# A change to a kernel

A Trainium2 kernel in raw Bass for eight cores. Each change is traced through the code before it is run; then its result is given, and at the end why.

## The inputs

The reference program's inputs, by name, type and shape, before any split over the cores:

~~~text
L0_attn_x: float32 [32, 256, 128]
L0_attn_W_in: float32 [128, 512]
L0_attn_conv_w: float32 [256, 4]
L0_attn_conv_b: float32 [256]
L0_attn_W_x: float32 [256, 96]
L0_attn_W_dt: float32 [64, 256]
L0_attn_b_dt: float32 [256]
L0_attn_A_log: float32 [256, 16]
L0_attn_D: float32 [256]
L0_attn_W_out: float32 [256, 128]
L0_ffn_wqkv: float32 [2, 128, 1536]
L0_ffn_q_scale: float32 [2, 64]
L0_ffn_k_scale: float32 [2, 64]
L0_ffn_wo: float32 [2, 512, 128]
L0_ffn_ln_g: float32 [2, 128]
L0_ffn_ln_b: float32 [2, 128]
L0_ffn_w1: float32 [2, 128, 682]
L0_ffn_b1: float32 [2, 682]
L0_ffn_w2: float32 [2, 341, 128]
L0_ffn_b2: float32 [2, 128]
L0_c: float32 [32, 128]
L0_wmod: float32 [128, 768]
~~~

## The kernel

This version passes the check below. Parts that the changes do not touch are left out, as marked.

~~~python
import math
from contextlib import ExitStack
import numpy as np
from concourse import mybir
FP32 = mybir.dt.float32
BF16 = mybir.dt.bfloat16
FP32R = mybir.dt.float32r
ALU = mybir.AluOpType
ACT = mybir.ActivationFunctionType
AX = mybir.AxisListType
CORES = 8
ALL_BATCH, SEQ, DIM = 32, 256, 128
BATCH = ALL_BATCH // CORES
INNER = 256
HALVES = INNER // 128
STATE = 16
TAPS = 4
# ... lines 18 to 26 left out
TOK = 2 * SEQ
# ... lines 28 to 63 left out
def after(eng, sem, count):
    if count > 0:
        eng.wait_ge(sem, count)
# ... lines 67 to 70 left out
def block_kernel(nc, a, out):
    ctx = ExitStack()
    with ctx:
        def sb(name, shape, dt=FP32):
            return ctx.enter_context(nc.sbuf_tensor(name, shape, dt))
        def sem(name):
            return ctx.enter_context(nc.semaphore(name))
# ... lines 78 to 84 left out
        conv_w = sb("conv_w", [128, HALVES, TAPS])
        conv_b = sb("conv_b", [128, HALVES])
# ... lines 87 to 105 left out
        xf = sb("xf", [128, BATCH * SEQ])
        hf = [sb(f"hf{i}", [128, BATCH * SEQ], FP32R) for i in range(2)]
        low_banks = [ctx.enter_context(nc.psum_tensor(f"bank{i}", [128, 512], FP32)) for i in range(2)]
        dbu = ctx.enter_context(nc.psum_tensor("dbu", [128, HALVES, TOK], FP32))
        high_banks = [ctx.enter_context(nc.psum_tensor(f"bank{i}", [128, 512], FP32)) for i in range(4, 8)]
        psum = low_banks + [dbu[:, k, :] for k in range(HALVES)] + high_banks
        s_ident, s_center, s_cond, s_wmod, s_win = [sem(f"s_{n}") for n in "ident center cond wmod win".split()]
        s_w = sem("s_w")
        s_late = sem("s_late")
        s_cast = sem("s_cast")
# ... lines 116 to 121 stand in the diff
        s_set_dve = sem("s_set_dve")
        s_set_pool = sem("s_set_pool")
        s_x = [[sem(f"s_x{i}{h}") for h in range(2)] for i in range(PAIRS)]
        s_out = [sem("s_out0"), sem("s_out1")]
        SET_DVE = 13
        x_rows = a["x"].rearrange("b s d -> (b s) d")
        out_rows = out.rearrange("b s d -> (b s) d")
        m_ctx = ExitStack()
        def msb(name, shape, dt=FP32):
            return m_ctx.enter_context(nc.sbuf_tensor(name, shape, dt))
        us = [msb(f"us{i}", [128, HALVES, TOK]) for i in range(2)]
        sr = [msb(f"sr{i}", [128, HALVES, TOK]) for i in range(2)]
# ... lines 134 to 137 left out
        def esb(name, shape, dt=FP32):
            return e_ctx.enter_context(nc.sbuf_tensor(name, shape, dt))
        xin = [esb(f"xin{i}", [128, 4, DIM]) for i in range(PAIRS)]
        xs = esb("xs", [128, TOK])
        sq = esb("sq", [128, TOK])
        rstd = esb("rstd", [128, TOK])
        h_mod = esb("h_mod", [128, TOK])
        rope = esb("rope", [128, 2, 4, DH])
        qks = esb("qks", [128, DEPTH, 2, DH])
        cond = esb("cond", [BATCH, DIM])
        wmod = esb("wmod", [128, 6 * DIM])
        condT = esb("condT", [128, BATCH])
# ... lines 150 to 155 stand in the diff
        cv = esb("cv", [128, HALVES, 2, SEQ])
        dr_rest = esb("dr_rest", [96, TOK])
        dr, rest = dr_rest[0:RANK, :], dr_rest[64:96, :]
        sp_abs = esb("sp_abs", [128, HALVES, TOK])
        sp_ln = esb("sp_ln", [128, HALVES, TOK])
        sel_row = esb("sel_row", [96, 32])
        parts, delta, du = [], [], []
        for i in range(PAIRS):
            if i == LAST:
                sel = esb("sel", [96, 32, 128], BF16)
            parts.append(esb(f"parts{i}", [96, TOK], BF16))
            delta.append(esb(f"delta{i}", [128, HALVES, TOK]))
            du.append(esb(f"du{i}", [128, HALVES, TOK]))
        dA = [esb(f"dA{i}", [128, HALVES, 2, SEQ]) for i in range(2)]
        hst = [esb(f"hst{i}", [128, HALVES, TOK]) for i in range(RING)]
        cs = [esb(f"cs{i}", [128, TOK]) for i in range(2)]
        WLOADS = [
            (conv_w[:, :, :], a["conv_w"].rearrange("(h p) k -> p h k", p=128)),
            (conv_b[:, :], a["conv_b"].rearrange("(h p) -> p h", p=128)),
            (w_x[:, :, :], a["W_x"].rearrange("(h p) k -> p h k", p=128)),
            (w_dt[:, :], a["W_dt"]),
            (b_dt[:, :], a["b_dt"].rearrange("(h p) -> p h", p=128)),
            (a_neg[:, :, :], a["A_log"].rearrange("(h p) k -> p h k", p=128)),
            (skip_d[:, :], a["D"].rearrange("(h p) -> p h", p=128)),
            (w_out[:, :, :], a["W_out"].rearrange("(h p) k -> p h k", p=128)),
# ... lines 181 to 186 stand in the diff
            (w1_whole[0][:, :], a["w1"][0]),
            (wqkv_whole[1][:, :], a["wqkv"][1]),
            (w1_whole[1][:, :], a["w1"][1]),
            (wo[:, :, :, :], a["wo"].rearrange("l (k p) n -> p l k n", p=128)),
            (ln_g[:, :], a["ln_g"].rearrange("l p -> p l")),
            (ln_b[:, :], a["ln_b"].rearrange("l p -> p l")),
            (b2[:, :], a["b2"].rearrange("l p -> p l")),
            (w2[:, 0, 0:2, :], a["w2"][0, 0:256, :].rearrange("(k p) n -> p k n", p=128)),
            (w2[:, 1, 0:2, :], a["w2"][1, 0:256, :].rearrange("(k p) n -> p k n", p=128)),
# ... lines 196 to 204 left out
        ALL_W, ALL_LATE = 16 * len(WLOADS), 16 * len(LATE_LOADS)
        pA, pB = psum[0:2]
        bC, bB, yp = psum[4], psum[5], psum[6:8]
        (xT_done, xs_done, cen_done, sq_done, var_done, ln_done, rstd_done, hn_done, h_done,
         u_done, res_done, sr_done, cv0_done, us_done, xdbl_done, dr_done,
         hi_done, rest_done, mid_done, split_done, dt_done, abs_done, exp_done, spl_done, pos_done,
         delta_done, du_done) = [[sem(f"first_{n}"), sem(n)] for n in (
             "xT xs cen sq var ln rstd hn h u res sr cv0 us xdbl dr hi rest mid split dt abs "
             "exp spl pos delta du").split()]
        conv_step, cv_done = [[[sem(f"{first}{n}_half{k}") for k in range(HALVES)] for first in ("first_", "")]
                              for n in ("conv", "cv")]
        (bcB_done, bcC_done, dA_done, dBu_done, scan_done, cs_done, hc_done,
         y_done, yd_done, z_done, out_done, xn_done, x1_done, cen2_done, sq2_done, var2_done,
         ln2_done, rstd2_done, hn2_done, xf_done) = [sem(n) for n in (
             "bcB bcC dA dBu scan cs hc y yd z out xn x1 cen2 sq2 var2 ln2 rstd2 hn2 xf").split()]
# ... lines 220 to 224 left out
        hT = [[asb(f"hT{i}{n}", [128, SEQ], FP32R) for n in range(2)] for i in range(2)]
# ... lines 226 to 251 left out
        (ht_done, hl_done, qk_done, sqk_done, ss_done, ssm_done, lss_done, est_done, step_done, rn_done,
         rot_done, add_done, kn_done, tq_done, tk_done, qT_done, kT_done, v_done, vs_done, s_done, mx_done,
         nb_done, p_done, tp_done, pT_done, o_done, rd_done, on_done, to_done, oT_done, wo_done, xr_done,
         ac_done, asq_done, avar_done, aln_done, arstd_done, b1_done, ahf_done, hf_done, hfl_done) = [
             sem("a_" + n) for n in (
                 "ht hl qk sqk ss ssm lss est step rn rot add kn tq tk qT kT v vs s mx nb p tp pT o rd on to oT "
                 "wo xr ac asq avar aln arstd b1 ahf hf hfl").split()]
        (g_done, ge_done, mid_done_f, w2_done, xo_done, fo_done, fT_done, so_done) = [
            sem("f_" + n) for n in "g ge mid w2 xo fo fT so".split()]
        def tokens(buf, pair):
            return buf[:, pair * TOK:(pair + 1) * TOK]
        def rows_of(buf, e):
            at = (e % BATCH) * SEQ
            return buf[:, at:at + SEQ]
# ... lines 266 to 271 left out
        def head_banks(pair, half):
            return psum[6:8] if (pair, half) == (0, 1) else psum[0:2]
# ... lines 274 to 277 left out
        def seqs(buf):
            return buf.rearrange("p (b s) -> p b s", s=SEQ)
        @block.sync
        def _(sp):
# ... lines 282 to 287 left out
            sp.dma_start(w_in[:, :], a["W_in"]).then_inc(s_win, 16)
            with nc.allow_non_contiguous_dma(reason="short vectors put one element on a partition, once"):
                for dst, src in WLOADS:
                    sp.dma_start(dst, src).then_inc(s_w, 16)
                sp.dma_start(wqkv_whole[0][:, :], a["wqkv"][0]).then_inc(s_wqkv, 16)
                load_x(1, 1, slice(0, 4))
                for dst, src in LATE_LOADS:
                    sp.dma_start(dst, src).then_inc(s_late, 16)
# ... lines 296 to 303 left out
        def _(pool):
# ... lines 305 to 312 left out
            last.then_inc(s_set_pool, 1)
            pool.dma_start(mask[:, :, :], a["c_mask"].rearrange("p (t m) -> p t m", t=2)).then_inc(s_cast, 16)
            for k in range(2):
                pool.memset(center_of[k][:, :], 0.0).then_inc(s_set_pool, 1)
            pool.wait_ge(s_center, 16)
            pool.wait_ge(s_set_pool, 3)
            for k in range(2):
                rows = slice(64 * k, 64 * k + 64)
                pool.tensor_copy(center_of[k][rows, :], center[rows, :]).then_inc(s_set_pool, 1)
            pool.wait_ge(s_set_pool, 5)
# ... lines 323 to 334 left out
                pool.wait_ge(mid_done[h], f + 1)
                pool.tensor_tensor(parts[f][32:64, c], rest[:, c], parts[f][64:96, c],
                                   ALU.subtract).then_inc(split_done[h], 1)
                pool.wait_ge(split_done[h], f + 1)
            def head_du(f, h):
                c = cols_of(f, h)
                pool.wait_ge(delta_done[h], f * 2 + 2)
                pool.wait_ge(us_done[h], f * 2 + 2)
                pool.tensor_tensor(du[f][:, :, c], delta[f][:, :, c], us[f][:, :, c],
                                   ALU.mult).then_inc(du_done[h], 1)
# ... lines 345 to 350 stand in the diff
                scale_of = qks[:, layer, c, :]
                pool.tensor_tensor(tables[:, layer, :, 2 * c, :], rope[:, :, 2 * c, :],
                                   scale_of.unsqueeze(1).broadcast_to([128, 2, DH]), ALU.mult)
                for s in range(2):
                    o = 1 - s
                    last = pool.tensor_tensor(tables[:, layer, :, 2 * c + 1, s * half:(s + 1) * half],
                                              rope[:, :, 2 * c + 1, s * half:(s + 1) * half],
                                              scale_of[:, o * half:(o + 1) * half].unsqueeze(1)
                                              .broadcast_to([128, 2, half]), ALU.mult)
                last.then_inc(s_made, 1)
# ... lines 361 to 363 left out
            def weigh(pair, n):
# ... lines 365 to 368 left out
                pool.tensor_tensor(tile, tile, cs[n % 2][:, :].unsqueeze(1).broadcast_to([128, HALVES, TOK]),
                                   ALU.mult).then_inc(hc_done, 1)
            def low_part(k, whole, parts_of, layer):
                pool.wait_ge(s_hi, (1, 4, 4, 6)[k])
                hi, lo = [part[:, layer, :] for part in parts_of]
                pool.tensor_tensor(lo, whole[layer][:, :], hi.bitcast(FP32), ALU.subtract).then_inc(s_lo, 1)
            def first_sets():
                for k in range(2):
                    for n in range(2):
                        pool.memset(hT[k][n][:, 0:1].bitcast(FP32), 0.0)
                    pool.memset(vs[k][:, :, :, DH:DH + 1], 1.0).then_inc(s_set_pool, 1)
                pool.wait_ge(s_set_pool, 7)
            def shift_rest(e):
                if e < 2:
                    pool.wait_ge(hc_done, (2 * STATE - 2, 2 * STATE)[e])
                pool.wait_ge(ht_done, e + 1)
                after(pool, kn_done, 2 * e - 2)
                after(pool, v_done, 2 * e - 2)
                hi, lo = hT[e % 2]
                x = rows_of(xf, e)
                pool.tensor_tensor(lo[0:64, :], x[0:64, :], hi[0:64, :].bitcast(FP32), ALU.subtract)
                pool.tensor_tensor(lo[64:128, 1:SEQ], x[64:128, 0:SEQ - 1], hi[64:128, 1:SEQ].bitcast(FP32),
# ... lines 391 to 396 left out
            def newton(e, t):
                k = 2 * e + t
                pool.wait_ge(est_done, k + 1)
                pool.tensor_tensor(rn_step[t][:, :], rn_est[t][:, :], rn_est[t][:, :],
                                   ALU.mult).then_inc(step_done, 1)
                for n, other in enumerate((ssm[t], newton_a, newton_b)):
                    pool.wait_ge(step_done, 4 * k + n + 1)
                    pool.tensor_tensor(rn_step[t][:, :], rn_step[t][:, :], other[:, :],
                                       ALU.add if n == 2 else ALU.mult).then_inc(step_done, 1)
# ... lines 406 to 408 left out
                pool.tensor_tensor(rn[e % 2][t][:, :], rn_est[t][:, :], rn_step[t][:, :],
                                   ALU.mult).then_inc(rn_done, 1)
            def scale_key(e, t):
# ... lines 412 to 414 left out
                pool.tensor_tensor(
                    k3, k3, rn[e % 2][t][:, HEADS:].unsqueeze(2).broadcast_to([128, HEADS, DH]),
                    ALU.mult).then_inc(kn_done, 1)
            def norm_rest(e):
                pool.wait_ge(ahf_done, e + 1)
                pool.tensor_tensor(rows_of(hf[1], e), a_hf[:, :], rows_of(hf[0], e).bitcast(FP32),
                                   ALU.subtract).then_inc(hfl_done, 1)
            head_keep(0)
            head_delta(0, 0, 0)
            head_delta(0, 0, 1)
# ... lines 425 to 430 stand in the diff
            make_table(1, 1)
            weigh(0, 1)
            weigh(0, 2)
            weigh(0, 3)
            weigh(0, 4)
            weigh(0, 5)
            head_keep(1)
            weigh(0, 6)
            weigh(0, 7)
# ... lines 440 to 499 left out
        def _(act):
# ... lines 501 to 507 left out
            def decay(pair, n):
# ... lines 509 to 516 left out
                for k in range(HALVES):
                    last = act.activation(dA[r][:, k, :, 1:], seqs(delta[pair][:, k, :])[:, :, 1:],
                                          ACT.Exp, scale=a_neg[:, k, n:n + 1])
                last.then_inc(dA_done, 1)
            def keep_c(pair, n):
# ... lines 522 to 524 left out
                act.activation(cs[n % 2][:, :], bC[:, :], ACT.Copy).then_inc(cs_done, 1)
            def head_x(f, h):
# ... lines 527 to 530 left out
                act.activation(xs[:, c], head_banks(f, h)[0][:, c], ACT.Copy).then_inc(xs_done[h], 1)
            def head_square(f, h):
                c = cols_of(f, h)
                act.wait_ge(cen_done[h], f + 1)
                act.activation(sq[:, c], head_banks(f, h)[1][:, c], ACT.Square).then_inc(sq_done[h], 1)
            def head_rstd(f, h):
                c = cols_of(f, h)
                if f == 0:
                    act.wait_ge(s_set_pool, 1)
                act.wait_ge(var_done[h], f + 1)
                after(act, hn_done[1], f)
                act.activation(rstd[:, c], head_banks(f, h)[0][:, c], ACT.Ln, bias=eps[:, 0:1]).then_inc(ln_done[h], 1)
                act.wait_ge(ln_done[h], f + 1)
                act.activation(rstd[:, c], rstd[:, c], ACT.Exp, scale=-0.5).then_inc(rstd_done[h], 1)
            def head_modulate(f, h):
                act.wait_ge(hn_done[h], f + 1)
                for j in range(2):
                    c = slice(j * SEQ, (j + 1) * SEQ)
                    last = act.activation(h_mod[:, c], h_mod[:, c], ACT.Identity,
                                          scale=mod[:, 1, f * 2 + j:f * 2 + j + 1],
                                          bias=mod[:, 0, f * 2 + j:f * 2 + j + 1])
                last.then_inc(h_done[h], 1)
            def head_tap(f, h):
                act.wait_ge(s_w, ALL_W)
                for k in range(HALVES):
                    act.wait_ge(u_done[h], f * 2 + k + 1)
                    after(act, us_done[1], f * 2)
                    act.activation(cv[:, k, seqs_of(f, h), :], seqs(head_banks(f, h)[k][:, cols_of(f, h)]), ACT.Identity,
                                   scale=conv_w[:, k, TAPS - 1:TAPS], bias=conv_b[:, k:k + 1]).then_inc(cv0_done[h], 1)
            def head_gate(f, h):
                for k in range(HALVES):
                    act.wait_ge(res_done[h], f * 2 + k + 1)
                    after(act, z_done, f - 1)
                    act.activation(sr[f][:, k, cols_of(f, h)], res_banks(f, h)[k][:, cols_of(f, h)],
# ... lines 565 to 572 stand in the diff
                bank, c = head_banks(f, h)[0], cols_of(f, h)
                act.wait_ge(xdbl_done[h], f + 1)
                after(act, dt_done[1], 2 * f)
                act.activation(dr[:, c], bank[0:RANK, c], ACT.Copy).then_inc(dr_done[h], 1)
                after(act, bcC_done, (f - 1) * STATE)
                act.activation(parts[f][0:32, c], bank[RANK:RANK + 2 * STATE, c], ACT.Copy).then_inc(hi_done[h], 1)
            def head_softplus(f, h, channels):
                c = cols_of(f, h)
                after(act, dA_done, (f - 1) * STATE)
                after(act, du_done[1], f - 1)
                for k in channels if f or h else ():
                    bank = head_banks(f, h)[1 - k]
                    act.wait_ge(dt_done[h], f * 2 + k + 1)
                    after(act, spl_done[h], f * 2 - 1 + k)
                    act.activation(sp_abs[:, k, c], bank[:, c], ACT.Abs, bias=b_dt[:, k:k + 1]).then_inc(abs_done[h], 1)
                    if f == 0:
                        continue
                    act.activation(delta[f][:, k, c], bank[:, c], ACT.Relu, bias=b_dt[:, k:k + 1]
# ... lines 591 to 594 left out
                for k in channels:
                    act.wait_ge(exp_done[h], f * 2 + k + 1)
                    after(act, delta_done[1], f * 2)
                    act.activation(sp_ln[:, k, c], sp_abs[:, k, c], ACT.Ln, bias=1.0).then_inc(spl_done[h], 1)
            def tail_square(e):
                act.wait_ge(cen2_done, e + 1)
                after(act, xf_done, e)
                act.activation(sq2[:, :], tail_banks(e)[0][:, :], ACT.Square).then_inc(sq2_done, 1)
            def tail_rstd(e):
                act.wait_ge(var2_done, e + 1)
                after(act, hn2_done, e)
                act.activation(rstd2[:, :], tail_banks(e)[1][:, :], ACT.Ln, bias=eps[:, 0:1]).then_inc(ln2_done, 1)
                act.wait_ge(ln2_done, e + 1)
                act.activation(rstd2[:, :], rstd2[:, :], ACT.Exp, scale=-0.5).then_inc(rstd2_done, 1)
            def tail_modulate(e):
                act.wait_ge(hn2_done, e + 1)
                for j in range(2):
                    at = e * 2 + j
                    last = act.activation(xf[:, at * SEQ:(at + 1) * SEQ], sq2[:, j * SEQ:(j + 1) * SEQ], ACT.Identity,
                                          scale=mod[:, 4, at:at + 1], bias=mod[:, 3, at:at + 1])
                last.then_inc(xf_done, 1)
            def high_part(whole, parts_of, layer):
                if whole is w1_whole:
                    act.wait_ge(b1_done, 1)
                    act.activation(whole[layer][:, :], whole[layer][:, :], ACT.Copy,
                                   scale=ln_g[:, layer:layer + 1]).then_inc(s_hi, 1)
                    act.wait_ge(s_hi, 3 + 2 * layer)
                else:
# ... lines 623 to 628 stand in the diff
                act.activation(sqk[t][:, c * QKV:(c + 1) * QKV], front[c][:, :], ACT.Square).then_inc(sqk_done, 1)
            def norms(e, t):
                k = 2 * e + t
                act.wait_ge(ssm_done, k + 1)
                after(act, est_done, k - 1)
                act.activation(ln_ss[t][:, :], ssm[t][:, :], ACT.Ln, scale=2.0 ** SS_BITS).then_inc(lss_done, 1)
                act.wait_ge(lss_done, k + 1)
                after(act, rn_done, k - 1)
                act.activation(rn_est[t][:, :], ln_ss[t][:, :], ACT.Exp, scale=-0.5,
                               bias=rn_shift[:, 0:1]).then_inc(est_done, 1)
            def keep_turned(kept, e, t, bank):
                after(act, s_done, 4 * (e - 1))
                return act.activation(kept[e % 2][:, :, t * 128:(t + 1) * 128],
                                      bank[:, :].rearrange("p (k c) -> p k c", k=4), ACT.Copy)
# ... lines 643 to 648 left out
            def keep_v(e, t):
                if e == 0:
                    act.wait_ge(s_set_pool, 7)
# ... lines 652 to 655 left out
                act.activation(vs[e % 2][there, 1, :, 0:DH], v_tile[near, :, :], ACT.Copy)
                act.activation(vs[e % 2][:, 2 * t, :, 0:DH], v_tile, ACT.Copy).then_inc(vs_done, 1)
            def exps(e, t, hp):
# ... lines 659 to 661 left out
                for k in range(4):
                    h = 2 * k + hp
                    last = act.activation(pr[hp][:, k, :], sc[hp][:, k * 128:(k + 1) * 128], ACT.Exp,
                                          scale=rn[e % 2][t][:, h:h + 1], bias=nb[hp][:, k:k + 1])
                last.then_inc(p_done, 1)
            def keep_heads(e, t):
                act.wait_ge(to_done, 2 * e + t + 1)
                after(act, wo_done, e - 1)
                act.activation(oT[e % 2][:, :, t * 128:(t + 1) * 128],
                               tb[t][:, :].rearrange("p (k c) -> p k c", k=4), ACT.Copy).then_inc(oT_done, 1)
# ... lines 672 to 675 left out
            def norm_rstd(e):
                act.wait_ge(avar_done, e + 1)
                after(act, ahf_done, e)
                act.activation(a_rstd[:, :], op[0][:, 0:SEQ], ACT.Ln, bias=eps[:, 0:1]).then_inc(aln_done, 1)
                act.wait_ge(aln_done, e + 1)
                act.activation(a_rstd[:, :], a_rstd[:, :], ACT.Exp, scale=-0.5).then_inc(arstd_done, 1)
            def gelu_rows(u, j):
                m = HID_BLOCKS[j][1]
                k = u * 3 + j
                act.wait_ge(g_done, k + 1)
                after(act, mid_done_f, k - 1)
                act.activation(ge[k % 2][0:m, :], front[j % 2][0:m, 0:SEQ], ACT.Gelu,
                               bias=b1[0:m, u // BATCH, 1, j:j + 1]).then_inc(ge_done, 1)
            def keep_out(u):
                o = u - FIRST_OUT
                act.wait_ge(fT_done, o + 1)
                after(act, s_out[o % 2], 16 * (o // 2))
# ... lines 693 to 698 stand in the diff
            head_square(0, 0)
            head_x(0, 1)
            head_square(0, 1)
            head_rstd(0, 0)
            head_rstd(0, 1)
            act.preload_act_table_set("silu_and_others")
            head_tap(0, 0)
            head_tap(0, 1)
            head_silu(0, 0)
            head_gate(0, 0)
            head_silu(0, 1)
# ... lines 710 to 720 left out
            head_x(1, 1)
            decay(0, 2)
            keep_c(0, 2)
            head_square(1, 1)
            decay(0, 3)
            keep_c(0, 3)
            head_rstd(1, 1)
            decay(0, 4)
            keep_c(0, 4)
# ... lines 730 to 736 stand in the diff
            keep_c(0, 7)
# ... lines 738 to 745 stand in the diff
            head_rank(1, 1)
            decay(0, 10)
            keep_c(0, 10)
            head_softplus(1, 1, [0])
            decay(0, 11)
            keep_c(0, 11)
            head_softplus(1, 1, [1])
            decay(0, 12)
            keep_c(0, 12)
# ... lines 755 to 780 left out
            decay(1, 8)
            keep_c(1, 8)
            tail_square(0)
            decay(1, 9)
            keep_c(1, 9)
            decay(1, 10)
            keep_c(1, 10)
            tail_rstd(0)
            decay(1, 11)
            keep_c(1, 11)
# ... lines 791 to 802 stand in the diff
            squares(0, 1, 0)
            squares(0, 1, 1)
            keep_query(0, 0)
            keep_v(0, 0)
            tail_square(LAST)
            norms(0, 1)
            keep_key(0, 0)
            squares(1, 0, 0)
            keep_v(0, 1)
            tail_rstd(LAST)
# ... lines 813 to 870 left out
        def _(dve):
# ... lines 872 to 874 left out
            def head_norm(f, h):
# ... lines 876 to 880 left out
                dve.tensor_tensor(h_mod[:, c], head_banks(f, h)[1][:, c], rstd[:, c], ALU.mult).then_inc(hn_done[h], 1)
# ... lines 882 to 885 left out
                for j in range(sequences.start, sequences.stop):
                    c = slice(j * SEQ, (j + 1) * SEQ)
                    last = dve.tensor_scalar(h_mod[:, c], h_mod[:, c], scalar_of(1, f, j),
                                             scalar_of(0, f, j), ALU.mult, ALU.add)
                last.then_inc(h_done[h], 1)
            def head_conv(f, h, k, back):
                if back == 1:
                    dve.wait_ge(s_w, ALL_W)
                    dve.wait_ge(cv0_done[h], f * 2 + k + 1)
                else:
                    dve.wait_ge(conv_step[h][k], f * (TAPS - 2) + back - 1)
                at = seqs_of(f, h)
                tap = TAPS - 1 - back
                rows = cv[:, k, at, back:]
                u = seqs(head_banks(f, h)[k][:, cols_of(f, h)])[:, :, 0:SEQ - back]
                dve.scalar_tensor_tensor(rows, u, conv_w[:, k, tap:tap + 1], rows, ALU.mult, ALU.add
                                         ).then_inc((cv_done if back == TAPS - 1 else conv_step)[h][k], 1)
            def head_split(f, h):
                c = cols_of(f, h)
                bc = head_banks(f, h)[0][RANK:RANK + 2 * STATE, c]
# ... lines 906 to 914 left out
            def head_positive(h):
                c = cols_of(0, h)
                for k in range(HALVES):
                    bank = head_banks(0, h)[1 - k]
# ... lines 919 to 929 left out
            def head_du(f, h):
                c = cols_of(f, h)
                dve.wait_ge(delta_done[h], f * 2 + 2)
                dve.wait_ge(us_done[h], f * 2 + 2)
                dve.tensor_tensor(du[f][:, :, c], delta[f][:, :, c], us[f][:, :, c],
                                  ALU.mult).then_inc(du_done[h], 1)
            def product(pair, n):
# ... lines 937 to 939 left out
                if g == 0:
                    for h in range(2):
                        dve.wait_ge(sr_done[h], 2)
                dve.wait_ge(bcB_done, g + 1)
                after(dve, scan_done, g)
                dve.tensor_tensor(dbu[:, :, :], du[pair][:, :, :],
                                  bB[:, :].unsqueeze(1).broadcast_to([128, HALVES, TOK]),
                                  ALU.mult).then_inc(dBu_done, 1)
            def scan(pair, n):
# ... lines 949 to 952 left out
                dve.tensor_tensor_scan(hst[n % RING][:, :, :].rearrange("p k s -> p (k s)"),
                                       dA[n % 2][:, :, :, :].rearrange("p k b s -> p (k b s)"),
                                       dbu[:, :, :].rearrange("p k s -> p (k s)"),
                                       0.0, ALU.mult, ALU.add).then_inc(scan_done, 1)
# ... lines 957 to 964 left out
            def tail_gate(e):
                dve.wait_ge(y_done, e * STATE + STATE)
                after(dve, out_done, e)
                for k in range(HALVES):
                    last = dve.scalar_tensor_tensor(z[:, k, :], us[e][:, k, :], skip_d[:, k:k + 1],
                                                    yp[k][:, :], ALU.mult, ALU.add)
                last.then_inc(yd_done, 1)
                if e == LAST:
                    dve.wait_ge(yd_done, e + 1)
                    dve.tensor_tensor(z[:, :, :], z[:, :, :], sr[e][:, :, :], ALU.mult).then_inc(z_last, 1)
            def tail_residual(e):
                dve.wait_ge(out_done, e + 1)
                dve.wait_ge(x1_done, e + 1)
                for j in range(2):
                    cur = x1[:, e * TOK + j * SEQ:e * TOK + (j + 1) * SEQ]
                    last = dve.scalar_tensor_tensor(cur, tail_banks(e)[0][:, j * SEQ:(j + 1) * SEQ], scalar_of(2, e, j),
                                                    cur, ALU.mult, ALU.add)
                last.then_inc(xn_done, 1)
            def tail_norm(e):
                dve.wait_ge(rstd2_done, e + 1)
                dve.tensor_tensor(sq2[:, :], tail_banks(e)[0][:, :], rstd2[:, :], ALU.mult).then_inc(hn2_done, 1)
                if e < LAST:
                    return
                dve.wait_ge(hn2_done, e + 1)
                for j in range(2):
                    last = dve.tensor_scalar(xf[:, e * TOK + j * SEQ:e * TOK + (j + 1) * SEQ],
                                             sq2[:, j * SEQ:(j + 1) * SEQ], scalar_of(4, e, j),
                                             scalar_of(3, e, j), ALU.mult, ALU.add)
                last.then_inc(xf_done, 1)
            def shifted(dst, x):
# ... lines 995 to 1002 stand in the diff
                    dve.wait_ge(xo_done, e - BATCH + 1)
                after(dve, v_done, 2 * e - 2)
                shifted(hT[e % 2][0], rows_of(xf, e)).then_inc(ht_done, 1)
            def rotate(e, t, c):
                if e % BATCH == 0 and t == 0:
                    dve.wait_ge(s_made, 4 + 2 * (e // BATCH) + c)
                layer = e // BATCH
                dve.wait_ge(sqk_done, 4 * e + 2 * t + c + 1)
                after(dve, (tq_done, tk_done)[c], 2 * (e - 1) + t + 1)
                after(dve, add_done, 4 * (e - 1) + 2 * t + c + 1)
                src = front[c][:, :].rearrange("p (h d) -> p h d", h=HEADS)
                table = tables[:, layer, t, 2 * c, :].unsqueeze(1).broadcast_to([128, HEADS, DH])
                dve.tensor_tensor(rot_a[t][:, c, :].rearrange("p (h d) -> p h d", h=HEADS),
                                  src, table, ALU.mult)
                for s in range(2):
                    o = 1 - s
                    table = tables[:, layer, t, 2 * c + 1, s * half:(s + 1) * half]
                    last = dve.tensor_tensor(
                        rot_b[t][:, c, :].rearrange("p (h d) -> p h d", h=HEADS)[:, :, s * half:(s + 1) * half],
                        src[:, :, o * half:(o + 1) * half],
                        table.unsqueeze(1).broadcast_to([128, HEADS, half]), ALU.mult)
# ... lines 1024 to 1033 left out
            def maxima(e, t, hp):
# ... lines 1035 to 1042 left out
                dve.scalar_tensor_tensor(nb[hp][:, :], mx[hp][:, :], -1.0,
                                         rn[e % 2][t][:, hp:HEADS:2], ALU.mult, ALU.mult).then_inc(nb_done, 1)
# ... lines 1045 to 1050 left out
            def normalise(e, t, hp):
# ... lines 1052 to 1058 left out
                dve.tensor_tensor(
                    on[t][:, :].rearrange("p (k s d) -> p k s d", k=4, s=2)[:, :, hp, :],
                    o4[:, :, 0:DH], rd[hp][:, :].unsqueeze(2).broadcast_to([128, 4, DH]),
                    ALU.mult).then_inc(on_done, 1)
            def residual(e):
                dve.wait_ge(wo_done, e + 1)
                cur = rows_of(xf, e)
                dve.tensor_tensor(cur, op[0][:, 0:SEQ], cur, ALU.add).then_inc(xr_done, 1)
            def norm_out(e):
                dve.wait_ge(arstd_done, e + 1)
                after(dve, g_done, 3 * (e - BATCH) + 3)
                dve.tensor_tensor(rows_of(hf[0], e), op[1][:, 0:SEQ], a_rstd[:, :], ALU.mult).then_inc(hf_done, 1)
                after(dve, hfl_done, e)
                dve.tensor_tensor(a_hf[:, :], op[1][:, 0:SEQ], a_rstd[:, :], ALU.mult).then_inc(ahf_done, 1)
            def mid_rows(u, j):
# ... lines 1074 to 1077 left out
                dve.scalar_tensor_tensor(mid[j][0:m, :], front[j % 2][0:m, SEQ:2 * SEQ],
                                         b1[0:m, u // BATCH, 0, j:j + 1], ge[k % 2][0:m, :],
                                         ALU.add, ALU.mult).then_inc(mid_done_f, 1)
            def residual_out(u):
                layer, seq = divmod(u, BATCH)
                dve.wait_ge(w2_done, u * 3 + 3)
                dve.scalar_tensor_tensor(rows_of(xf, u), front[1][:, 0:SEQ], b2[:, layer:layer + 1],
                                         rows_of(xf, u), ALU.add, ALU.add).then_inc(xo_done, 1)
                if u >= FIRST_OUT:
                    dve.wait_ge(xo_done, u + 1)
                    after(dve, fT_done, u - FIRST_OUT)
                    dve.scalar_tensor_tensor(fo[:, :], rows_of(xf, u), mod[:, 5, seq:seq + 1],
                                             rows_of(x1, u), ALU.mult, ALU.add).then_inc(fo_done, 1)
# ... lines 1091 to 1095 left out
            def set_cond():
# ... lines 1097 to 1101 left out
                dve.tensor_tensor(condT[:, :], condT[:, :], psum[2][:, 0:BATCH], ALU.mult).then_inc(s_set_dve, 1)
            def select_rows():
                dve.wait_ge(s_made, 2)
                dve.tensor_copy(sel[:, :, :], sel_row[:, :].unsqueeze(2).broadcast_to([96, 32, 128])).then_inc(s_made, 1)
# ... lines 1106 to 1110 left out
            def mod_rest():
# ... lines 1112 to 1116 left out
                for n, k in enumerate((2, 5)):
                    dve.tensor_scalar(gate_abs[:, n, :], mod[:, k, :], -1.0, None, ALU.mult).then_inc(s_set_dve, 1)
                    dve.tensor_scalar(gate_sign[:, n, :], mod[:, k, :], 0.0, 2.0, ALU.is_ge, ALU.mult)
# ... lines 1120 to 1125 left out
                dve.scalar_tensor_tensor(mod[:, 2:6:3, :], gate_sign[:, :, :], -1.0, gate_abs[:, :, :],
                                         ALU.add, ALU.mult).then_inc(s_set_dve, 1)
            def negate_rates():
                dve.wait_ge(s_set_act, 2)
                dve.tensor_scalar(a_neg[:, :, :], a_neg[:, :, :], -1.0, None, ALU.mult).then_inc(s_set_dve, 1)
# ... lines 1131 to 1136 left out
            head_conv(0, 0, 0, 1)
            head_conv(0, 0, 1, 1)
            head_conv(0, 0, 0, 2)
            head_conv(0, 0, 1, 2)
            head_conv(0, 0, 0, 3)
            head_conv(0, 0, 1, 3)
            head_conv(0, 1, 0, 1)
            head_conv(0, 1, 1, 1)
            head_conv(0, 1, 0, 2)
            head_conv(0, 1, 1, 2)
            head_conv(0, 1, 0, 3)
            head_conv(0, 1, 1, 3)
# ... lines 1149 to 1157 left out
            scan(0, 0)
            product(0, 1)
            scan(0, 1)
            product(0, 2)
            scan(0, 2)
            product(0, 3)
            scan(0, 3)
            head_norm(1, 1)
            product(0, 4)
# ... lines 1167 to 1180 stand in the diff
            scan(0, 8)
            product(0, 9)
            scan(0, 9)
            head_split(1, 1)
            product(0, 10)
            scan(0, 10)
            product(0, 11)
            scan(0, 11)
            product(0, 12)
# ... lines 1190 to 1216 left out
            scan(1, 8)
            product(1, 9)
            scan(1, 9)
            product(1, 10)
            scan(1, 10)
            product(1, 11)
            scan(1, 11)
            tail_norm(0)
            product(1, 12)
# ... lines 1226 to 1232 stand in the diff
            scan(1, 15)
# ... lines 1234 to 1240 stand in the diff
            rotate(0, 1, 1)
            norm_sums(0, 1)
            rotate(1, 0, 0)
            maxima(0, 0, 0)
            tail_norm(LAST)
            maxima(0, 0, 1)
            shift_in(2)
            rotate(1, 0, 1)
            norm_sums(1, 0)
            rotate(1, 1, 0)
            maxima(0, 1, 0)
            for b in SLOTS:
# ... lines 1253 to 1282 left out
                if has(b + 3):
                    shift_in(b + 3)
# ... lines 1285 to 1296 left out
        def _(pe):
            def head_transpose(f, h):
# ... lines 1299 to 1303 left out
                for t in tiles:
                    last = pe.transpose(head_banks(f, h)[0][:, t * 128:(t + 1) * 128], xin[f][:, t, :], ident[:, :])
                last.then_inc(xT_done[h], 1)
            def head_center(f, h):
# ... lines 1308 to 1311 left out
                pe.matmul(head_banks(f, h)[1][:, c], center[:, :], xs[:, c], start=True, stop=True
                          ).then_inc(cen_done[h], 1)
            def head_var(f, h):
                c = cols_of(f, h)
                if f == 0:
                    pe.wait_ge(s_set_pool, 1)
                pe.wait_ge(sq_done[h], f + 1)
                pe.matmul(head_banks(f, h)[0][:, c], mean_w[:, :], sq[:, c], start=True, stop=True
                          ).then_inc(var_done[h], 1)
            def head_u(f, h):
                c = cols_of(f, h)
                if f == 0:
                    pe.wait_ge(s_win, 16)
                pe.wait_ge(h_done[h], f + 1)
# ... lines 1326 to 1336 stand in the diff
                c = cols_of(f, h)
                if f == 0:
                    pe.wait_ge(s_w, ALL_W)
                pe.wait_ge(us_done[h], f * 2 + 2)
                for k in range(HALVES):
                    last = pe.matmul(head_banks(f, h)[0][0:RANK + 2 * STATE, c], w_x[:, k, :], us[f][:, k, c],
                                     start=(k == 0), stop=(k == HALVES - 1))
                last.then_inc(xdbl_done[h], 1)
            def head_dt(f, h):
                c = cols_of(f, h)
                pe.wait_ge(dr_done[h], f + 1)
                after(pe, ln2_done, f - 1)
                pe.matmul(head_banks(f, h)[1][:, c], w_dt[:, 0:128], dr[:, c], start=True, stop=True
                          ).then_inc(dt_done[h], 1)
                pe.wait_ge(rest_done[h], f + 1)
                pe.matmul(head_banks(f, h)[0][:, c], w_dt[:, 128:256], dr[:, c], start=True, stop=True
                          ).then_inc(dt_done[h], 1)
# ... lines 1354 to 1366 left out
            def tail_var(e):
                if e + 1 < LAST:
                    pe.wait_ge(sr_done[1], 2 * e + 6)
# ... lines 1370 to 1373 left out
            def broadcast_b(pair, n):
# ... lines 1375 to 1377 left out
                if g == 0:
                    pe.wait_ge(split_done[0], 1)
                    pe.wait_ge(sr_done[1], 2)
# ... lines 1381 to 1390 left out
            def bias_rows():
                pe.wait_ge(s_late, ALL_LATE)
# ... lines 1393 to 1400 left out
            def reduce_state(pair, n):
                if n == 0:
                    after(pe, yd_done, pair)
# ... lines 1404 to 1413 left out
            def query_key(e, t, c):
                pe.wait_ge(ht_done, e + 1)
# ... lines 1416 to 1427 left out
                tokens_of = [h[:, t * 128:(t + 1) * 128] for h in hT[e % 2]]
# ... lines 1429 to 1432 left out
            def value_rows(e, t):
                pe.wait_ge(rot_done, 4 * e + t + 3)
                tokens_of = [h[:, t * 128:(t + 1) * 128] for h in hT[e % 2]]
# ... lines 1436 to 1451 left out
            def mask_scores(t, hp):
                pe.matmul(sc[hp][:, :], identb[:, :],
                          mask[:, t, :].unsqueeze(1).broadcast_to([128, 4, 128]),
                          start=True, stop=False, skip_group_check=True)
            def scores_near(e):
# ... lines 1457 to 1464 left out
                for k in range(4):
                    cols = slice(k * 128, (k + 1) * 128)
                    for hp in range(2):
                        rows = slice(64 * hp, 64 * hp + 64)
                        last = pe.matmul(sc[hp][:, cols], qe[rows, k, 0:128], ke[rows, k, 0:128],
                                         start=False, stop=True, skip_group_check=True)
                        if k == 3:
                            last.then_inc(s_done, 1)
            def scores_far(e):
# ... lines 1474 to 1479 left out
                for k in range(4):
                    cols = slice(k * 128, (k + 1) * 128)
                    for hp in range(2):
                        rows = slice(64 * hp, 64 * hp + 64)
                        for w in range(2):
                            last = pe.matmul(sc[hp][64 * w:64 * w + 64, cols],
                                             qe[rows, k, 128 + 64 * w:192 + 64 * w],
                                             ke[rows, k, 64 + 64 * w:192 + 64 * w],
                                             start=False, stop=True, skip_group_check=True)
# ... lines 1489 to 1536 left out
            def norm_center(e):
                pe.wait_ge(xr_done, e + 1)
                cur = rows_of(xf, e)
                pe.matmul(op[1][:, 0:SEQ], center_of[0][:, :], cur, start=True, stop=False, skip_group_check=True)
                pe.matmul(op[1][:, 1:SEQ], center_of[1][:, :], cur[:, 0:SEQ - 1], start=False, stop=True,
                          skip_group_check=True).then_inc(ac_done, 1)
# ... lines 1543 to 1545 left out
            def gate_rows(u, j):
# ... lines 1547 to 1558 left out
                tokens_of = [rows_of(h, u) for h in hf]
# ... lines 1560 to 1578 left out
            def keep_busy(bank, count):
                for _ in range(count):
                    pe.matmul(bank[:, 0:256], mean_w[:, :], mean_w[:, :].unsqueeze(1).broadcast_to([128, 2, 128]),
# ... lines 1582 to 1586 left out
            def mod_rows(rows, bank):
# ... lines 1588 to 1590 left out
                else:
                    pe.wait_ge(s_w, ALL_W)
                    pe.wait_ge(sr_done[0], 2)
# ... lines 1594 to 1597 left out
            pe.wait_ge(s_set_pool, 1)
# ... lines 1599 to 1608 left out
            head_u(0, 0)
            head_u(0, 1)
# ... lines 1611 to 1624 left out
            head_transpose(1, 1)
            broadcast_b(0, 2)
            broadcast_c(0, 2)
            head_center(1, 1)
            broadcast_b(0, 3)
            broadcast_c(0, 3)
            head_var(1, 1)
            reduce_state(0, 0)
            broadcast_b(0, 4)
            broadcast_c(0, 4)
# ... lines 1635 to 1641 stand in the diff
            reduce_state(0, 3)
            broadcast_b(0, 7)
            broadcast_c(0, 7)
            reduce_state(0, 4)
            broadcast_b(0, 8)
            broadcast_c(0, 8)
            head_res(1, 1)
            reduce_state(0, 5)
            broadcast_b(0, 9)
            broadcast_c(0, 9)
# ... lines 1652 to 1812 left out
_NAMES = {
    "L0_attn_x": "x", "L0_attn_W_in": "W_in", "L0_attn_conv_w": "conv_w", "L0_attn_conv_b": "conv_b",
# ... lines 1815 to 1829 left out
    for core in range(CORES):
# ... lines 1831 to 1840 left out
~~~

## The check

Each version is built for the chip and then run in the instruction-level simulator with its race detector on. The run must end, and the outputs must be finite and agree with the reference within bounds. A version can fail by a data race, a semaphore race, a deadlock, NaN or inf, wrong values, a read of memory that it has not written, or a refusal by the build. The simulator fills memory that was never written with NaN and refuses most reads of bytes that still belong to an earlier tile.

## Change 1, to the kernel above

~~~diff
--- before.py
+++ after.py
@@ -116,6 +116,7 @@
         s_made = sem("s_made")
         s_wqkv = sem("s_wqkv")
         s_mod = sem("s_mod")
+        taps_done = sem("taps")
         z_last = sem("z_last")
         s_hi, s_lo = sem("s_hi"), sem("s_lo")
         s_set_act = sem("s_set_act")
@@ -150,6 +151,7 @@
         gate_abs = esb("gate_abs", [128, 2, BATCH])
         gate_sign = esb("gate_sign", [128, 2, BATCH])
         w_in = esb("w_in", [128, 2 * INNER])
+        w_conv = esb("w_conv", [128, INNER, TAPS])
         w_x = esb("w_x", [128, HALVES, RANK + 2 * STATE])
         w_dt = esb("w_dt", [RANK, INNER])
         wqkv_whole.insert(0, esb("wqkv_whole0", [128, 3 * QKV]))
@@ -181,6 +183,7 @@
             (wmod[:, 2 * DIM:], a["wmod"][:, 2 * DIM:]),
         ]
         LATE_LOADS = [
+            (w_conv[:, :, :], a["conv_w"].partition_broadcast(128)),
             (rope[:, :, :, :], a["c_rope"].rearrange("p (b k d) -> p b k d", b=2, k=4)),
             (qks[:, :, 0, :], a["q_scale"].partition_broadcast(128)),
             (qks[:, :, 1, :], a["k_scale"].partition_broadcast(128)),
@@ -345,6 +348,12 @@
             def tail_gate(e):
                 pool.wait_ge(yd_done, e + 1)
                 pool.tensor_tensor(z[:, :, :], z[:, :, :], sr[e][:, :, :], ALU.mult).then_inc(z_done, 1)
+            def fold_taps():
+                pool.wait_ge(s_late, ALL_LATE)
+                pool.wait_ge(s_win, 16)
+                pool.tensor_tensor(w_conv[:, :, :], w_conv[:, :, :],
+                                   w_in[:, 0:INNER].unsqueeze(2).broadcast_to([128, INNER, TAPS]),
+                                   ALU.mult).then_inc(taps_done, 1)
             def make_table(layer, c):
                 half = DH // 2
                 pool.wait_ge(s_late, ALL_LATE)
@@ -425,6 +434,7 @@
             head_delta(0, 1, 0)
             head_delta(0, 1, 1)
             weigh(0, 0)
+            fold_taps()
             make_table(0, 0)
             make_table(0, 1)
             make_table(1, 0)
@@ -565,8 +575,12 @@
                                    ACT.Silu).then_inc(sr_done[h], 1)
             def head_silu(f, h):
                 for k in range(HALVES):
+                    if f:
+                        act.wait_ge(u_done[1], f * 2 + k + 1)
+                        act.activation(us[f][:, k, :], head_banks(f, h)[k][:, :], ACT.Silu,
+                                       bias=conv_b[:, k:k + 1]).then_inc(us_done[1], 1)
+                        continue
                     act.wait_ge(cv_done[h][k], f + 1)
-                    after(act, yd_done, f - 1)
                     act.activation(seqs(us[f][:, k, cols_of(f, h)]), cv[:, k, seqs_of(f, h), :],
                                    ACT.Silu).then_inc(us_done[h], 1)
             def head_rank(f, h):
@@ -623,6 +637,12 @@
                     act.wait_ge(s_wqkv, 16)
                     after(act, s_late, ALL_LATE * layer)
                 act.activation(parts_of[0][:, layer, :], whole[layer][:, :], ACT.Copy).then_inc(s_hi, 1)
+            def shift_first(e):
+                act.wait_ge(s_set_pool, 7)
+                act.wait_ge(xf_done, 1)
+                hi, x = hT[e % 2][0], rows_of(xf, e)
+                act.activation(hi[0:64, :], x[0:64, :], ACT.Copy)
+                act.activation(hi[64:128, 1:SEQ], x[64:128, 0:SEQ - 1], ACT.Copy).then_inc(ht_done, 1)
             def squares(e, t, c):
                 act.wait_ge(qk_done, 4 * e + 2 * t + c + 1)
                 after(act, ss_done, 2 * (e - 1) + t + 1)
@@ -693,6 +713,7 @@
                 act.activation(so[o % 2][:, :, :], front[1][:, 0:SEQ].rearrange("p (t d) -> p t d", t=2),
                                ACT.Copy).then_inc(so_done, 1)
             def decay_rates():
+                act.wait_ge(s_w, ALL_W)
                 act.activation(a_neg[:, :, :], a_neg[:, :, :], ACT.Exp).then_inc(s_set_act, 1)
             cond_exp()
             head_x(0, 0)
@@ -730,7 +751,6 @@
             head_modulate(1, 1)
             decay(0, 5)
             keep_c(0, 5)
-            head_tap(1, 1)
             decay(0, 6)
             keep_c(0, 6)
             decay(0, 7)
@@ -738,8 +758,8 @@
             decay(0, 8)
             keep_c(0, 8)
             act.preload_act_table_set("silu_and_others")
+            head_silu(1, 1)
             head_gate(1, 1)
-            head_silu(1, 1)
             act.preload_act_table_set("natural_log_exp_and_others")
             decay(0, 9)
             keep_c(0, 9)
@@ -791,12 +811,14 @@
             decay(1, 12)
             keep_c(1, 12)
             tail_modulate(0)
+            shift_first(0)
             decay(1, 13)
             keep_c(1, 13)
             decay(1, 14)
             keep_c(1, 14)
             squares(0, 0, 0)
             squares(0, 0, 1)
+            shift_first(1)
             decay(1, 15)
             keep_c(1, 15)
             norms(0, 0)
@@ -995,8 +1017,8 @@
                 dve.tensor_scalar(dst[0:64, :], x[0:64, :], 1.0, None, ALU.mult)
                 return dve.tensor_scalar(dst[64:128, 1:SEQ], x[64:128, 0:SEQ - 1], 1.0, None, ALU.mult)
             def shift_in(e):
-                if e == 0:
-                    dve.wait_ge(s_set_pool, 7)
+                if e == 2:
+                    dve.wait_ge(ht_done, 2)
                 if e < BATCH:
                     dve.wait_ge(xf_done, e // 2 + 1)
                 else:
@@ -1167,14 +1189,8 @@
             scan(0, 4)
             product(0, 5)
             scan(0, 5)
-            head_conv(1, 1, 0, 1)
-            head_conv(1, 1, 0, 2)
-            head_conv(1, 1, 0, 3)
             product(0, 6)
             scan(0, 6)
-            head_conv(1, 1, 1, 1)
-            head_conv(1, 1, 1, 2)
-            head_conv(1, 1, 1, 3)
             product(0, 7)
             scan(0, 7)
             product(0, 8)
@@ -1226,7 +1242,6 @@
             scan(1, 12)
             product(1, 13)
             scan(1, 13)
-            shift_in(0)
             product(1, 14)
             scan(1, 14)
             product(1, 15)
@@ -1234,7 +1249,6 @@
             rotate(0, 0, 0)
             rotate(0, 0, 1)
             norm_sums(0, 0)
-            shift_in(1)
             tail_gate(LAST)
             rotate(0, 1, 0)
             tail_residual(LAST)
@@ -1326,11 +1340,21 @@
                 for k in range(HALVES):
                     pe.matmul(head_banks(f, h)[k][:, c], w_in[:, k * 128:(k + 1) * 128], h_mod[:, c],
                               start=True, stop=True).then_inc(u_done[h], 1)
+            def conv_u(k, back):
+                if back == 0:
+                    pe.wait_ge(taps_done, 1)
+                    pe.wait_ge(h_done[1], 2)
+                tap = TAPS - 1 - back
+                last = pe.matmul(seqs(head_banks(1, 1)[k][:, :])[:, :, back:], w_conv[:, k * 128:(k + 1) * 128, tap],
+                                 seqs(h_mod[:, :])[:, :, 0:SEQ - back], start=(back == 0), stop=(back == TAPS - 1),
+                                 skip_group_check=True)
+                if back == TAPS - 1:
+                    last.then_inc(u_done[1], 1)
             def head_res(f, h):
                 c = cols_of(f, h)
                 for k in range(HALVES):
                     if f:
-                        pe.wait_ge(cv_done[1][k], 2)
+                        pe.wait_ge(us_done[1], 2 + k + 1)
                     pe.matmul(res_banks(f, h)[k][:, c], w_in[:, INNER + k * 128:INNER + (k + 1) * 128],
                               h_mod[:, c], start=True, stop=True).then_inc(res_done[h], 1)
             def head_xdbl(f, h):
@@ -1635,7 +1659,14 @@
             reduce_state(0, 1)
             broadcast_b(0, 5)
             broadcast_c(0, 5)
-            head_u(1, 1)
+            conv_u(0, 0)
+            conv_u(0, 1)
+            conv_u(0, 2)
+            conv_u(0, 3)
+            conv_u(1, 0)
+            conv_u(1, 1)
+            conv_u(1, 2)
+            conv_u(1, 3)
             reduce_state(0, 2)
             broadcast_b(0, 6)
             broadcast_c(0, 6)
~~~

### Trace

1. Diff in order.
- New semaphore `taps_done`. New SBUF tile `w_conv` [128, 256, 4] FP32, 4096 bytes per partition.
- One more `LATE_LOADS` entry fills `w_conv` from `conv_w`.
- Pool `fold_taps` runs after `weigh(0, 0)`, in place on `w_conv`.
- `head_silu` for f=1 reads PSUM with bias and writes `us[1]`. `after(act, yd_done, f - 1)` is gone.
- ACT `shift_first` writes `hT[0][0]` and `hT[1][0]`. `decay_rates` gains a wait on `s_w`.
- `head_tap(1, 1)` is gone. `head_silu(1, 1)` now precedes `head_gate(1, 1)`.
- DVE `shift_in` waits `ht_done` 2 at e=2. `shift_in(0)`, `shift_in(1)` and six `head_conv(1, 1, ...)` calls are gone.
- PE `conv_u` replaces `head_u(1, 1)`. `head_res` waits `us_done[1]` instead of `cv_done`.

2. Load and fold. `a["conv_w"].partition_broadcast(128)` gives [128, 256, 4], matching the tile. `ALL_LATE` is `16 * len(LATE_LOADS)`, so the count grows with the list. `fold_taps` waits `ALL_LATE` and `s_win` 16 before reading both inputs, and all operands are in SBUF, which Pool may access. Broadcasting `w_in[:, 0:INNER]` along the last dim gives W_in[d,c]*conv_w[c,t]. `make_table` waited on `s_late` at almost the same place, and the DMA queue on SP does not depend on Pool there. The writer of `w_conv` is complete before its readers.

3. Convolution arithmetic. For k=0: back=0 uses tap 3 over [128, 2, 256] with `start=True`; back=1 uses tap 2, writes columns 1..255 of each sequence and reads 0..254; back=3 uses tap 0, writes 3..255, reads 0..252, and increments `u_done[1]`. The first matmul covers all 512 columns of one 2 KiB bank, so every `has_written` bit is set and the later ones add. k=1 does the same in the next bank. The missing leading columns are the zero padding of each sequence, as in `head_conv`. The stationary slice has step 4 along the free dim, and the output stays in one bank, so the operands are legal. The values match.

4. Counts. f=0 on half 1 leaves `u_done[1]` = 2, `us_done[1]` = 2, `h_done[1]` = 1. `conv_u(0, 0)` waits `h_done[1]` 2. Its groups raise `u_done[1]` to 3 and 4; silu waits 3 and 4 and raises `us_done[1]` to 3 and 4. `head_res` waits `us_done[1]` 3 and 4. ACT issues silu before gate, while gate needs `res_done[1]` 3 and 4. With the new waits, the old gate-first order would have formed a cycle; the new order has none.

5. `us[1]` and bias. The dropped wait had count 0 at f=1 and -1 at f=0, so it never waited. `conv_b` is covered by ACT's earlier `act.wait_ge(s_w, ALL_W)` in `head_tap(0, 0)`. Silu is preloaded above the call. Nothing opens here.

6. Bank reuse in `head_res`. The old wait `cv_done[1][k]` 2 protected the convolution's reads of bank k, which shows that `res_banks(1, 1)[k]` is the bank holding u. The definition of `res_banks` is left out, but the other banks are busy: `dbu` takes 2 and 3, `bC` and `bB` take 4 and 5, `yp` takes 6 and 7. Only `psum[0:2]` remains. The new wait on `us_done[1]` holds the overwrite until silu has read bank k, so this transition closes.

7. The next writer of the same bank is `head_xdbl(1, 1)`: `pe.wait_ge(us_done[h], f * 2 + 2)`, then matmuls into `head_banks(f, h)[0]`, which is bank 0. Question: does that wait still cover `head_gate(1, 1)`, whose activation reads `res_banks(f, h)[0]`?
Before the change ACT issued gate(k=0), gate(k=1), silu(k=0), silu(k=1), on what the Trainium skill's PSUM page calls a strict FIFO queue. `us_done[1]` = 4 came after both gate reads.
Now the order is silu(0), silu(1), gate(0), gate(1). `us_done[1]` reaches 4 before gate(0), which needs `res_done[1]` 3. `head_xdbl` at f=1 waits on neither `sr_done` nor `res_done`; its body is printed in full.

8. Could earlier PE waits cover it? After `head_res(1, 1)` PE issues `reduce_state(0, 5)`, `broadcast_b(0, 9)` and `broadcast_c(0, 9)`. `broadcast_c(0, 9)` reuses `bC` and thus needs at most `keep_c(0, 8)`, which ACT issues before silu. `reduce_state(0, 5)` needs the state from `weigh(0, 5)`. `broadcast_b(0, 9)` needs `product(0, 8)`. None follows gate. `broadcast_c(0, 10)` would need `keep_c(0, 9)`, which is after gate. The call site of `head_xdbl(1, 1)` is left out, but DVE places `head_split(1, 1)` before `product(0, 10)` and ACT places `head_rank(1, 1)` before `decay(0, 10)`. That fits an xdbl call between rounds 9 and 10. On that placement nothing orders gate's read of bank 0 against xdbl's write. The PSUM page says engines touching one bank and quadrant need a semaphore guard. `head_dt` writes bank 1 only after `dr_done`, which ACT gives after gate, so bank 1 is safe.

9. `shift_first`. ACT waits `s_set_pool` 7 and `xf_done` 1 and gives `ht_done` 1, then 2. DVE's `ht_done` wait of 2 before e=2 keeps two engines from mixing increments. The tiles were untouched by readers before. `shift_rest(0)` waits `hc_done` 30, i.e. `weigh(1, 13)`, which needs `keep_c(1, 13)`, issued before `squares(0, 0, 0)`. No cycle is printed; Pool's place for `first_sets()` is left out.

10. Space and the rest. Growth is 4096 bytes and the total cannot be formed. `w_conv` moves later `esb` tiles up. The allocations that reuse this space are left out. The wait in `decay_rates` only adds order after the load of `a_neg`.

11. Weighing. Arithmetic, counts and operand rules hold. The swap of silu and gate removed an implied order: `head_xdbl(1, 1)` may overwrite bank 0 while `head_gate(1, 1)` still reads it. The unseen part is the xdbl call site; only a place after `broadcast_c(0, 10)` would close it. The forecast is an unordered PSUM access.

Verdict before the run: it fails with a data race (chance of passing: 32 in 100).

### Result

The version failed with a data race.

~~~text
PsumBankConflict: PSUM bank conflict (core 0): Activation READ(bank0) and the earlier PE WRITE(bank0) both use PSUM bank 0, partitions 0-31, and nothing orders them: the earlier instruction is PE instruction #113 and engine Activation is only synchronized with PE instructions through #106.
Prior Instruction I-3225 :  PE Matmult out=[dt.float32@bank0_set:[[512, 96], [1, 512]]] in=[dt.float32@us1_set+512:[[1024, 128], [1, 512]], dt.float32@w_x_set+96:[[192, 128], [1, 96]]] start_tensor_calc=False stop_tensor_calc=True tile_size=(128, 128) tile_position=(0, 0)  update:S[xdbl]++1
Current Instruction I-796 : ACT Activation wait:S[res]>=3 out=[dt.float32@sr1_set:[[1024, 128], [1, 512]]] in=[dt.float32@bank0_set:[[512, 128], [1, 512]], 0, 1, 0] func=ActivationFunctionType.Silu  update:S[sr]++1
~~~

## Trying a fix

Step 7 found this: I-3225 is `head_xdbl(1, 1)` writing bank0, I-796 is `head_gate(1, 1)` at k=0, `S[res]>=3`, reading it into `sr1`. PE needs `sr_done[1]` as well as `us_done[1]`. Restoring gate-first would form step 4's cycle. Bank 1 stays covered by `dr_done`.

~~~diff
--- before.py
+++ after.py
@@ -1363,4 +1363,6 @@
                     pe.wait_ge(s_w, ALL_W)
                 pe.wait_ge(us_done[h], f * 2 + 2)
+                if f:
+                    pe.wait_ge(sr_done[1], f * 2 + 2)
                 for k in range(HALVES):
                     last = pe.matmul(head_banks(f, h)[0][0:RANK + 2 * STATE, c], w_x[:, k, :], us[f][:, k, c],
~~~

Pair 0 leaves `sr_done[1]` at 2, and `head_gate(1, 1)` raises it to 4, so the wait puts both gate reads before the bank 0 write. Gate needs only `head_res(1, 1)`, issued earlier on PE, so no cycle forms. No space is added. What remains is a fault hidden behind the first: the early ACT wait of `shift_first(0)` on `s_set_pool` 7, or reused SBUF under `hT`, both resting on left-out lines. Chance of passing: 66 in 100.

The patched version passed the check.

The run confirms that `head_xdbl(1, 1)` lacked an order after the gate, and that neither risk named in the forecast fails the check. The patched version was not run on a chip. The patch cures the fault and adds slightly more order than needed: a count of 3 covers bank 0, while `f * 2 + 2` asks for 4. The bank 0 matmuls thereby also wait for the k=1 gate's read of bank 1. That no cycle forms rests on the call site of `head_xdbl(1, 1)`, which is left out; the run ends, which bears it out. The change is otherwise kept.

## Why change 1 failed

A count orders a later writer only after work that precedes the increment. On ACT's in-order queue, the silu count therefore says nothing of a gate issued behind it. In the passing kernel both gates stood ahead of silu, so the full silu count implied that they had read their banks.

By the Trainium skill's page on PSUM, a TensorE write and a ScalarE read of one bank and quadrant at the same time raise `PSUM_COLLISION` and can corrupt the read. A matmul that lands first would give the gate the wrong contents. A chip is harmed too.

The trace in hindsight. The trace's forecast was right. Steps 6 and 7 decided it and hold: the shared bank, and the swap set against the sole `us_done` wait in `head_xdbl`.

Step 8 rested on the left-out call site of `head_xdbl(1, 1)` and placed it from neighbouring calls. The message confirms that nothing orders it against the gate. Step 6 inferred bank 0 for `res_banks(1, 1)[0]` by elimination, and the gate's input confirms it. Step 2's remark on the SP queue and step 9's open place of `first_sets()` also touched left-out lines; the patched version ends without a deadlock. Step 10 left the space total unformed; the patched version, which adds no tile to the change, builds.

To carry over. When two instructions are reordered on an in-order engine, check every wait on the count of the one now issued first: a later access on another engine may have relied on that count to imply that the other instruction had also finished with its memory.
